# A change to a kernel

A Trainium2 kernel in raw Bass. Each change is traced through the code before it is run; then its result is given, and at the end why.

## The inputs

The reference program's inputs, by name, type and shape:

~~~text
dense_ctx: float32 [2048, 16]
ids: int32 [2048, 32]
tbl_0: float32 [12500, 64]
tbl_1: float32 [12500, 64]
tbl_2: float32 [12500, 64]
tbl_3: float32 [1250, 64]
tbl_4: float32 [12500, 64]
tbl_5: float32 [12500, 64]
tbl_6: float32 [12500, 64]
tbl_7: float32 [125000, 64]
tbl_8: float32 [12500, 64]
tbl_9: float32 [1250, 64]
tbl_10: float32 [1000, 64]
tbl_11: float32 [1000, 64]
tbl_12: float32 [1250, 64]
tbl_13: float32 [1000, 64]
tbl_14: float32 [1250, 64]
tbl_15: float32 [1250, 64]
tbl_16: float32 [1250, 64]
tbl_17: float32 [12500, 64]
tbl_18: float32 [1000, 64]
tbl_19: float32 [12500, 64]
tbl_20: float32 [12500, 64]
tbl_21: float32 [125000, 64]
tbl_22: float32 [1000, 64]
tbl_23: float32 [1250, 64]
tbl_24: float32 [1000, 64]
tbl_25: float32 [1250, 64]
tbl_26: float32 [1000, 64]
tbl_27: float32 [1000, 64]
tbl_28: float32 [12500, 64]
tbl_29: float32 [12500, 64]
tbl_30: float32 [1000, 64]
tbl_31: float32 [12500, 64]
W_top1: float32 [512, 512]
b_top1: float32 [512]
W_top2: float32 [512, 256]
b_top2: float32 [256]
W_top3: float32 [256, 1]
~~~

## The kernel

This version passes the check below.

~~~python
from contextlib import ExitStack
import numpy as np
import concourse.bass as bass
from concourse import mybir
BATCH, FIELDS, DIM, DENSE = 2048, 32, 64, 16
HIDDEN1, HIDDEN2 = 512, 256
P = 128
TILES = 2
SUPER = TILES * P
SUPERS = BATCH // SUPER
HALF = FIELDS // 2
QUAD = P // FIELDS
QUADS = SUPER // QUAD
BATCH_Q = 8
GRAM_BATCHES = QUADS // BATCH_Q
GROUP_F = 4
GROUPS = FIELDS // GROUP_F
CHUNKS = HALF // QUAD
OT1, OT2 = HIDDEN1 // P, HIDDEN2 // P
VOCAB = [12500, 12500, 12500, 1250, 12500, 12500, 12500, 125000, 12500, 1250, 1000, 1000, 1250, 1000, 1250, 1250,
         1250, 12500, 1000, 12500, 12500, 125000, 1000, 1250, 1000, 1250, 1000, 1000, 12500, 12500, 1000, 12500]
LOOKED_UP = sorted(range(FIELDS), key=lambda f: (VOCAB[f], f))[:12]
GATHERED = [f for f in range(FIELDS) if f not in LOOKED_UP]
SLOT_FIELD = LOOKED_UP + GATHERED
UNITS = len(LOOKED_UP)
LOOKED_GROUPS = UNITS // GROUP_F
TP = 125
SPAN = [VOCAB[f] // TP for f in LOOKED_UP]
SPAN_MAX = max(SPAN)
SPAN_AT = [sum(SPAN[:u]) for u in range(UNITS + 1)]
PARTS = 3
RING = 4
PIECES = 4
PIECE = UNITS // PIECES
UNITS_BEFORE = [(UNITS * k // GRAM_BATCHES, UNITS * (k + 1) // GRAM_BATCHES) for k in range(GRAM_BATCHES)][::-1]
UNITS_BEFORE = [(UNITS - b, UNITS - a) for a, b in UNITS_BEFORE]
LAYER1_BEFORE, LAYER2_BEFORE, LAYER3_BEFORE = (4, 5), 6, 7
EMPTY = 2 * GROUPS // 2
GRAM_EMPTY = 2
def slot_meaning():
    pair = {}
    for a in range(FIELDS):
        for b in range(a + 1, FIELDS):
            pair[a, b] = len(pair)
    rows = np.zeros((P, CHUNKS), np.int64)
    second = np.zeros((FIELDS, HALF), np.int32)
    for n in range(FIELDS):
        for j in range(HALF):
            second[n, j] = j <= n if n < HALF else n - HALF < j
            other = HALF + j if second[n, j] else j
            if n == HALF + j:
                row = len(pair) + j
            else:
                row = pair[tuple(sorted((SLOT_FIELD[n], SLOT_FIELD[other])))]
            rows[(j // CHUNKS) * FIELDS + n, j % CHUNKS] = row
    assert sorted(rows.ravel()) == list(range(HIDDEN1))
    return rows, np.tile(second, (QUAD, QUAD))
def build(nc, ids, tables, dense, w1, b1, w2, b2, w3, identity, second, looked_ids, row_numbers, out):
    fp32, i32, bf16, fp16 = mybir.dt.float32, mybir.dt.int32, mybir.dt.bfloat16, mybir.dt.float16
    ALU, ACT, AX = mybir.AluOpType, mybir.ActivationFunctionType, mybir.AxisListType
    ids_v = ids.rearrange("(s t p) f -> s p t f", t=TILES, p=P)
    ctx = ExitStack()
    with ctx:
        def sb(name, shape, dt):
            return ctx.enter_context(nc.sbuf_tensor(name, shape, dt))
        def ps(name, shape, dt):
            return ctx.enter_context(nc.psum_tensor(name, shape, dt))
        def sem(name):
            return ctx.enter_context(nc.semaphore(name))
        index = sb("index", [P, 2, TILES, FIELDS], i32)
        rows = sb("rows", [P, 2, FIELDS, TILES, DIM], fp32)
        emb_t = sb("emb_t", [P, P, FIELDS], fp32)
        folded = sb("folded", [P, 2, QUAD, HALF, QUADS], fp32)
        pairs = sb("pairs", [P, QUAD, CHUNKS, QUADS], fp32)
        h1 = sb("h1", [P, OT1, SUPER], fp32)
        h2 = sb("h2", [P, OT2, SUPER], fp32)
        y = sb("y", [1, BATCH], fp32)
        w1_sb = sb("w1_sb", [P, CHUNKS, HIDDEN1], fp32)
        w2_sb = sb("w2_sb", [P, OT1, HIDDEN2], fp32)
        w3_sb = sb("w3_sb", [P, OT2], fp32)
        b1_sb = sb("b1_sb", [P, OT1], fp32)
        b2_sb = sb("b2_sb", [P, OT2], fp32)
        ident_sb = sb("ident_sb", [P, P], fp32)
        second_sb = sb("second_sb", [P, QUAD * HALF], i32)
        split_sb = sb("split_sb", [TP, SPAN_AT[-1], PARTS, DIM], bf16)
        row_sb = sb("row_sb", [TP, SPAN_AT[-1]], fp32)
        ids32 = sb("ids32", [TP, UNITS, SUPER], i32)
        ids16 = sb("ids16", [TP, UNITS, SUPER], fp16)
        onehot = sb("onehot", [TP, RING, SPAN_MAX, SUPER], bf16)
        spare = [emb_t[0:TP].rearrange("p b f -> p (b f)"), folded[0:TP, 1].rearrange("p i j q -> p (i j q)")]
        per_spare = UNITS // 2
        whole = [spare[u // per_spare][:, (SPAN_AT[u] - SPAN_AT[u - u % per_spare]) * DIM:
                                       (SPAN_AT[u + 1] - SPAN_AT[u - u % per_spare]) * DIM] for u in range(UNITS)]
        residue = [h1[0:TP].rearrange("p o b -> p (o b)"), pairs[0:TP].rearrange("p i j q -> p (i j q)")]
        turn_ps = ps("turn_ps", [P, 2, GROUP_F, P], fp32)
        gram_ps = ps("gram_ps", [P, 2, TILES, BATCH_Q // TILES, 2, QUAD * HALF], fp32)
        mlp_ps = ps("mlp_ps", [P, 2, 2, SUPER], fp32)
        turn_bank = [turn_ps[:, 0], turn_ps[:, 1]] + [
            mlp_ps[:, h].rearrange("p a b -> p (a b)").rearrange("p (k b) -> p k b", k=GROUP_F) for h in range(2)]
        index_loaded = [sem("index_loaded_even"), sem("index_loaded_odd")]
        rows_landed = [[sem(f"rows_landed_{p}_{g}") for g in range(GROUPS)] for p in range(2)]
        weights_loaded = sem("weights_loaded")
        ident_loaded = sem("ident_loaded")
        second_loaded = sem("second_loaded")
        turned = sem("turned")
        turned_by_act = sem("turned_by_act")
        turned_by_dve = sem("turned_by_dve")
        gram_ready = sem("gram_ready")
        first_copied = sem("first_copied")
        second_copied = sem("second_copied")
        pairs_moved = sem("pairs_moved")
        dense_placed = sem("dense_placed")
        layer1_ready = sem("layer1_ready")
        h1_ready = sem("h1_ready")
        layer2_ready = sem("layer2_ready")
        h2_ready = sem("h2_ready")
        layer3_ready = sem("layer3_ready")
        y_ready = sem("y_ready")
        y_stored = sem("y_stored")
        whole_loaded = [sem(f"whole_loaded_{u}") for u in range(UNITS)]
        row_loaded = sem("row_loaded")
        ids32_loaded = sem("ids32_loaded")
        ids_converted = sem("ids_converted")
        high_split = sem("high_split")
        high_taken = sem("high_taken")
        middle_split = sem("middle_split")
        table_split = sem("table_split")
        onehot_ready = sem("onehot_ready")
        lookup_ready = sem("lookup_ready")
        looked_up = sem("looked_up")
        gathers_begun = sem("gathers_begun")
        folds_begun = sem("folds_begun")
        block = ctx.enter_context(nc.Block())
        ids_v = ids.rearrange("(s t p) f -> s p t f", t=TILES, p=P)
        WEIGHTS = 5
        @block.sync
        def _(sp):
            sp.dma_start(index[:, 0], ids_v[0]).then_inc(index_loaded[0], 16)
            sp.dma_start(index[:, 1], ids_v[1]).then_inc(index_loaded[1], 16)
            sp.dma_start(ids32[:], looked_ids[0:1].to_broadcast([TP, UNITS, SUPER])).then_inc(ids32_loaded, 16)
            sp.dma_start(row_sb[:], row_numbers).then_inc(row_loaded, 16)
            for u, f in enumerate(LOOKED_UP):
                sp.dma_start(whole[u], tables[f].rearrange("(p c) d -> p (c d)", p=TP)).then_inc(whole_loaded[u], 16)
            sp.dma_start(ident_sb[:], identity).then_inc(ident_loaded, 16)
            sp.dma_start(second_sb[:], second).then_inc(second_loaded, 16)
            for to, of in ((w1_sb, w1), (b1_sb, b1), (w2_sb, w2), (b2_sb, b2), (w3_sb, w3)):
                sp.dma_start(to[:], of).then_inc(weights_loaded, 16)
            def rearrange_pairs(s, parity):
                sp.wait_ge(second_copied, GRAM_EMPTY + GRAM_BATCHES * (s + 1))
                for i in range(QUAD):
                    for jq in range(QUAD):
                        sp.dma_start(pairs[FIELDS * jq:FIELDS * (jq + 1), i],
                                     folded[FIELDS * i:FIELDS * (i + 1), parity, i, CHUNKS * jq:CHUNKS * (jq + 1), :]
                                     ).then_inc(pairs_moved, 16)
                sp.wait_ge(pairs_moved, 16 * QUAD * QUAD * (s + 1))
                for jj in range(CHUNKS):
                    sp.dma_start(pairs[HALF + jj:P:FIELDS + CHUNKS, :, jj, :],
                                 dense[s].rearrange("(a b) (i q) -> b a i q", b=CHUNKS, i=QUAD)[jj]
                                 ).then_inc(dense_placed, 16)
            def refill_index(s, parity):
                sp.wait_ge(turned, GROUPS * (s - 1))
                sp.dma_start(index[:, parity], ids_v[s]).then_inc(index_loaded[parity], 16)
            def refill_ids32(s):
                sp.wait_ge(ids_converted, PIECES * s)
                sp.dma_start(ids32[:], looked_ids[bass.ds(s, 1)].to_broadcast([TP, UNITS, SUPER])
                             ).then_inc(ids32_loaded, 16)
            refill_ids32(1)
            with sp.Fori(0, SUPERS // 2 - 1) as pair:
                refill_index(2 * pair + 2, 0)
                refill_ids32(2 * pair + 2)
                rearrange_pairs(2 * pair, 0)
                refill_index(2 * pair + 3, 1)
                refill_ids32(2 * pair + 3)
                rearrange_pairs(2 * pair + 1, 1)
            rearrange_pairs(SUPERS - 2, 0)
            rearrange_pairs(SUPERS - 1, 1)
            sp.wait_ge(y_ready, 1 + SUPERS)
            sp.dma_start(out.rearrange("b o -> o b"), y[:]).then_inc(y_stored, 16)
            sp.wait_ge(y_stored, 16)
        @block.gpsimd
        def _(pool):
            def gather(s, parity, turn):
                pool.wait_ge(index_loaded[parity], 16 * (turn + 1))
                pool.wait_ge(turned_by_act, EMPTY + GROUPS // 2 * (s - 1))
                pool.wait_ge(turned_by_dve, EMPTY + GROUPS // 2 * (s - 1))
                pool.sem_inc(gathers_begun, 1)
                for slot in range(UNITS, FIELDS):
                    f = SLOT_FIELD[slot]
                    for t in range(TILES):
                        nc.gpsimd.indirect_dma_start(
                            rows[:, parity, slot, t, :], None, tables[f][:, :],
                            bass.IndirectOffsetOnAxis(index[:, parity, t, f:f + 1], 0),
                        ).then_inc(rows_landed[parity][slot // GROUP_F], 16)
            with pool.Fori(0, SUPERS // 2) as pair:
                gather(2 * pair, 0, pair)
                gather(2 * pair + 1, 1, pair)
        @block.tensor
        def _(pe):
            def transpose_group(s, parity, turn, g, mlp):
                if g == 0:
                    pe.wait_ge(looked_up, UNITS * (s + 1))
                if g >= LOOKED_GROUPS:
                    pe.wait_ge(rows_landed[parity][g], 16 * TILES * GROUP_F * (turn + 1))
                if g == 3 and mlp:
                    pe.wait_ge(y_ready, s)
                if g >= 4:
                    pe.wait_ge((turned_by_act, turned_by_dve)[g % 2],
                               EMPTY + GROUPS // 2 * s + g // 2 - 1)
                for k in range(GROUP_F):
                    last = nc.tensor.transpose(turn_bank[g % 4][:, k, :],
                                               rows[:, parity, GROUP_F * g + k].rearrange("p t d -> p (t d)"), ident_sb[:])
                last.then_inc(turned, 1)
            def look_up(s, u, first=False):
                n = UNITS * s + u
                if first:
                    pe.wait_ge(table_split, u + 1)
                if u >= 2:
                    pe.wait_ge(looked_up, n - 1)
                elif not first:
                    pe.wait_ge((turned_by_act, turned_by_dve)[u], EMPTY + GROUPS // 2 * s - 1)
                pe.wait_ge(onehot_ready, n + 1)
                for t in range(TILES):
                    for c in range(SPAN[u]):
                        last = nc.tensor.matmul(
                            turn_ps[:, u % 2].rearrange("p k b -> p (k b)")[:, t * PARTS * DIM:(t + 1) * PARTS * DIM],
                            onehot[:, u % RING, c, P * t:P * (t + 1)],
                            split_sb[:, SPAN_AT[u] + c].rearrange("p a d -> p (a d)"),
                            start=(c == 0), stop=(c == SPAN[u] - 1))
                last.then_inc(lookup_ready, 1)
            def gram_batch(s, k):
                pe.wait_ge(second_copied, GRAM_EMPTY + GRAM_BATCHES * s + k - 1)
                for u in range(BATCH_Q):
                    quad = BATCH_Q * k + u
                    t, q = u % TILES, (BATCH_Q * k + u) // TILES
                    e = emb_t[DIM * t:DIM * (t + 1), QUAD * q:QUAD * (q + 1), :]
                    last = nc.tensor.matmul(gram_ps[:, k % 2, t, u // TILES].rearrange("p h ij -> p (h ij)"),
                                            e.rearrange("p b f -> p (b f)"),
                                            e.rearrange("p b (h j) -> p h b j", h=2),
                                            start=True, stop=True)
                last.then_inc(gram_ready, 1)
            def layer1_tile(s, o):
                if o == 0:
                    pe.wait_ge(dense_placed, 16 * CHUNKS * (s + 1))
                if o == OT1 // 2:
                    pe.wait_ge(y_ready, s + 1)
                for jj in range(CHUNKS):
                    last = nc.tensor.matmul(mlp_ps[:, o // 2, o % 2, :], w1_sb[:, jj, P * o:P * (o + 1)],
                                            pairs[:, :, jj, :], start=(jj == 0), stop=(jj == CHUNKS - 1))
                if o % 2:
                    last.then_inc(layer1_ready, 1)
            def layer2(s):
                pe.wait_ge(h1_ready, OT1 * (s + 1))
                for o in range(OT2):
                    for k in range(OT1):
                        last = nc.tensor.matmul(mlp_ps[:, 0, o, :], w2_sb[:, k, P * o:P * (o + 1)], h1[:, k, :],
                                                start=(k == 0), stop=(k == OT1 - 1))
                last.then_inc(layer2_ready, 1)
            def layer3(s):
                pe.wait_ge(h2_ready, OT2 * (s + 1))
                for k in range(OT2):
                    last = nc.tensor.matmul(mlp_ps[0:1, 1, 0, :], w3_sb[:, k:k + 1], h2[:, k, :],
                                            start=(k == 0), stop=(k == OT2 - 1))
                last.then_inc(layer3_ready, 1)
            def step(s, parity, turn, mlp=True, ahead=True):
                for g in range(GROUPS):
                    transpose_group(s, parity, turn, g, mlp)
                for k in range(GRAM_BATCHES):
                    if ahead:
                        for u in range(*UNITS_BEFORE[k]):
                            look_up(s + 1, u)
                    if k == 0:
                        pe.wait_ge(turned_by_act, EMPTY + GROUPS // 2 * (s + 1))
                        pe.wait_ge(turned_by_dve, EMPTY + GROUPS // 2 * (s + 1))
                    if mlp and k in LAYER1_BEFORE:
                        for o in range(OT1 // 2):
                            layer1_tile(s - 1, OT1 // 2 * LAYER1_BEFORE.index(k) + o)
                    if mlp and k == LAYER2_BEFORE:
                        layer2(s - 1)
                    if mlp and k == LAYER3_BEFORE:
                        layer3(s - 1)
                    gram_batch(s, k)
            for u in range(UNITS):
                look_up(0, u, first=True)
            pe.wait_ge(ident_loaded, 16)
            step(0, 0, 0, mlp=False)
            pe.wait_ge(weights_loaded, 16 * WEIGHTS)
            with pe.Fori(0, SUPERS // 2 - 1) as pair:
                step(2 * pair + 1, 1, pair)
                step(2 * pair + 2, 0, pair + 1)
            step(SUPERS - 1, 1, SUPERS // 2 - 1, ahead=False)
            for o in range(OT1):
                layer1_tile(SUPERS - 1, o)
            layer2(SUPERS - 1)
            layer3(SUPERS - 1)
        def drain_turned(engine, copy, done, s, g):
            engine.wait_ge(turned, GROUPS * s + g + 1)
            copy(emb_t[:, :, GROUP_F * g:GROUP_F * (g + 1)].rearrange("p b f -> p f b"),
                 turn_bank[g % 4]).then_inc(done, 1)
        def part(u, which):
            return split_sb[:, SPAN_AT[u]:SPAN_AT[u + 1], which, :]
        def table_rows(u, flat):
            return flat[:, 0:SPAN[u] * DIM].rearrange("p (c d) -> p c d", d=DIM)
        @block.scalar
        def _(act):
            act.sem_inc(turned_by_act, EMPTY)
            def layer1_half(s, half):
                act.wait_ge(layer1_ready, 2 * s + half + 1)
                for o in (2 * half, 2 * half + 1):
                    nc.scalar.activation(h1[:, o, :], mlp_ps[:, half, o % 2, :], ACT.Relu,
                                         bias=b1_sb[:, o:o + 1]).then_inc(h1_ready, 1)
            def convert(s, piece):
                if piece == 0:
                    act.wait_ge(ids32_loaded, 16 * (s + 1))
                us = slice(PIECE * piece, PIECE * (piece + 1))
                nc.scalar.copy(ids16[:, us, :], ids32[:, us, :]).then_inc(ids_converted, 1)
            def layer2_drain(s):
                act.wait_ge(layer2_ready, s + 1)
                for o in range(OT2):
                    nc.scalar.activation(h2[:, o, :], mlp_ps[:, 0, o, :], ACT.Relu,
                                         bias=b2_sb[:, o:o + 1]).then_inc(h2_ready, 1)
            def step(s, parity, mlp=True, ahead=True):
                for half in range(2):
                    for g in (4 * half, 4 * half + 2):
                        drain_turned(act, nc.scalar.copy, turned_by_act, s, g)
                        if ahead and half == 0:
                            convert(s + 1, g // 2)
                for k in range(GRAM_BATCHES):
                    if mlp and k in LAYER1_BEFORE:
                        layer1_half(s - 1, LAYER1_BEFORE.index(k))
                    if mlp and k == LAYER2_BEFORE:
                        layer2_drain(s - 1)
                    if ahead and k in (1, 2):
                        convert(s + 1, k + 1)
                    act.wait_ge(gram_ready, GRAM_BATCHES * s + k + 1)
                    nc.scalar.copy(folded[:, parity, :, :, BATCH_Q * k:BATCH_Q * (k + 1)].rearrange("p i j (q t) -> p t q (i j)", t=TILES),
                                   gram_ps[:, k % 2, :, :, 0, :]).then_inc(first_copied, 1)
            def high(u):
                act.wait_ge(whole_loaded[u], 16)
                nc.scalar.copy(part(u, 0), table_rows(u, whole[u])).then_inc(high_split, 1)
            def middle(u):
                act.wait_ge(high_taken, u + 1)
                nc.scalar.copy(part(u, 1), table_rows(u, residue[u % 2])).then_inc(middle_split, 1)
            high(0)
            for piece in range(PIECES):
                convert(0, piece)
            for u in range(UNITS):
                if u + 1 < UNITS:
                    high(u + 1)
                middle(u)
            step(0, 0, mlp=False)
            act.wait_ge(weights_loaded, 16 * WEIGHTS)
            with act.Fori(0, SUPERS // 2 - 1) as pair:
                step(2 * pair + 1, 1)
                step(2 * pair + 2, 0)
            step(SUPERS - 1, 1, ahead=False)
            layer1_half(SUPERS - 1, 0)
            layer1_half(SUPERS - 1, 1)
            layer2_drain(SUPERS - 1)
        @block.vector
        def _(dve):
            dve.sem_inc(turned_by_dve, EMPTY)
            dve.sem_inc(second_copied, GRAM_EMPTY)
            dve.sem_inc(y_ready, 1)
            def layer3_drain(s):
                dve.wait_ge(layer3_ready, s + 1)
                nc.vector.tensor_copy(y[:, bass.ds(s * SUPER, SUPER)].rearrange("o (t q i) -> o i q t", i=QUAD, t=TILES),
                                      mlp_ps[0:1, 1, 0, :].rearrange("o (i q t) -> o i q t", i=QUAD, t=TILES)).then_inc(y_ready, 1)
            def make_onehot(s, u):
                dve.wait_ge(ids_converted, PIECES * s + u // PIECE + 1)
                for c in range(SPAN[u]):
                    last = nc.vector.tensor_scalar(onehot[:, u % RING, c, :], ids16[:, u, :],
                                                   row_sb[:, SPAN_AT[u] + c:SPAN_AT[u] + c + 1], None, ALU.is_equal)
                last.then_inc(onehot_ready, 1)
            def add_parts(s, u, parity):
                dve.wait_ge(lookup_ready, UNITS * s + u + 1)
                nc.vector.reduce_sum(
                    rows[:, parity, u, :, :],
                    turn_ps[:, u % 2].rearrange("p k b -> p (k b)")[:, 0:TILES * PARTS * DIM]
                    .rearrange("p (t a d) -> p t d a", t=TILES, a=PARTS), AX.X).then_inc(looked_up, 1)
            def step(s, parity, mlp=True, ahead=True):
                for g in range(1, GROUPS, 2):
                    drain_turned(dve, nc.vector.tensor_copy, turned_by_dve, s, g)
                    if ahead:
                        make_onehot(s + 1, g // 2)
                for k in range(GRAM_BATCHES):
                    if ahead:
                        for u in range(*UNITS_BEFORE[k]):
                            add_parts(s + 1, u, 1 - parity)
                            if u + RING < UNITS:
                                make_onehot(s + 1, u + RING)
                    if mlp and k == LAYER3_BEFORE:
                        layer3_drain(s - 1)
                    dve.wait_ge(first_copied, GRAM_BATCHES * s + k + 1)
                    dve.sem_inc(folds_begun, 1)
                    nc.vector.copy_predicated(
                        folded[:, parity, :, :, BATCH_Q * k:BATCH_Q * (k + 1)].rearrange("p i j (q t) -> p t q (i j)", t=TILES),
                        second_sb[:].unsqueeze(1).unsqueeze(1).to_broadcast([P, TILES, BATCH_Q // TILES, QUAD * HALF]),
                        gram_ps[:, k % 2, :, :, 1, :]).then_inc(second_copied, 1)
            def take_high(u):
                if u >= 2:
                    dve.wait_ge(table_split, u - 1)
                dve.wait_ge(high_split, u + 1)
                nc.vector.tensor_tensor(table_rows(u, residue[u % 2]), table_rows(u, whole[u]), part(u, 0),
                                        ALU.subtract).then_inc(high_taken, 1)
            def low(u):
                dve.wait_ge(middle_split, u + 1)
                nc.vector.tensor_tensor(part(u, 2), table_rows(u, residue[u % 2]), part(u, 1),
                                        ALU.subtract).then_inc(table_split, 1)
            dve.wait_ge(row_loaded, 16)
            take_high(0)
            for u in range(UNITS):
                if u >= RING:
                    add_parts(0, u - RING, 0)
                make_onehot(0, u)
                if u + 1 < UNITS:
                    take_high(u + 1)
                low(u)
            for u in range(UNITS - RING, UNITS):
                add_parts(0, u, 0)
            dve.wait_ge(second_loaded, 16)
            step(0, 0, mlp=False)
            with dve.Fori(0, SUPERS // 2 - 1) as pair:
                step(2 * pair + 1, 1)
                step(2 * pair + 2, 0)
            step(SUPERS - 1, 1, ahead=False)
            layer3_drain(SUPERS - 1)
def kernel(**inputs):
    import concourse.bacc as bacc
    from concourse.bass_utils import run_bass_kernel_spmd
    nc = bacc.Bacc("TRN2", target_bir_lowering=False, num_devices=1)
    arrays = {}
    def given(name, a):
        a = np.ascontiguousarray(a)
        arrays[name] = a
        return nc.dram_tensor(name, a.shape, mybir.dt.from_np(a.dtype), kind="ExternalInput").ap()
    rows, second = slot_meaning()
    x = {k: np.asarray(v) for k, v in inputs.items()}
    ids = given("ids", x["ids"])
    tables = [given(f"tbl_{f}", x[f"tbl_{f}"]) for f in range(FIELDS)]
    dense = given("dense", x["dense_ctx"].reshape(SUPERS, TILES, P // QUAD, QUAD, DENSE).transpose(0, 4, 3, 2, 1)
                  .reshape(SUPERS, DENSE, SUPER))
    w1 = given("w1", x["W_top1"][rows])
    b1 = given("b1", x["b_top1"].reshape(OT1, P).T)
    w2 = given("w2", x["W_top2"].reshape(OT1, P, HIDDEN2).transpose(1, 0, 2))
    b2 = given("b2", x["b_top2"].reshape(OT2, P).T)
    w3 = given("w3", x["W_top3"].reshape(OT2, P).T)
    identity = given("identity", np.eye(P, dtype=np.float32))
    second = given("second", second)
    looked_ids = given("looked_ids", x["ids"][:, LOOKED_UP].reshape(SUPERS, SUPER, UNITS).transpose(0, 2, 1))
    row_numbers = given("row_numbers", np.concatenate(
        [np.arange(TP * n, dtype=np.float32).reshape(TP, n) for n in SPAN], axis=1))
    out = nc.dram_tensor("out", (BATCH, 1), mybir.dt.float32, kind="ExternalOutput").ap()
    build(nc, ids, tables, dense, w1, b1, w2, b2, w3, identity, second, looked_ids, row_numbers, out)
    return run_bass_kernel_spmd(nc, [arrays], core_ids=[0]).results[0]["out"]
~~~

## The check

Each version is built for the chip and then run in the instruction-level simulator with its race detector on. The run must end, and the outputs must be finite and agree with the reference within bounds. A version can fail by a data race, a semaphore race, a deadlock, NaN or inf, wrong values, a read of memory that it has not written, or a refusal by the build. The simulator fills memory that was never written with NaN and refuses most reads of bytes that still belong to an earlier tile.

## Change 1, to the kernel above

~~~diff
--- before.py
+++ after.py
@@ -23,20 +23,23 @@
 GATHERED = [f for f in range(FIELDS) if f not in LOOKED_UP]
 SLOT_FIELD = LOOKED_UP + GATHERED
 UNITS = len(LOOKED_UP)
-LOOKED_GROUPS = UNITS // GROUP_F
+GATHERS_IN = [sum(slot >= UNITS for slot in range(g * GROUP_F, (g + 1) * GROUP_F)) for g in range(GROUPS)]
 TP = 125
 SPAN = [VOCAB[f] // TP for f in LOOKED_UP]
 SPAN_MAX = max(SPAN)
+assert max(VOCAB[f] for f in LOOKED_UP) < 2048
 SPAN_AT = [sum(SPAN[:u]) for u in range(UNITS + 1)]
 PARTS = 3
 RING = 4
-PIECES = 4
-PIECE = UNITS // PIECES
+PIECES = [(0, 3), (3, 6), (6, 9), (9, UNITS)]
+PIECE_OF = [p for p, (a, b) in enumerate(PIECES) for _ in range(a, b)]
 UNITS_BEFORE = [(UNITS * k // GRAM_BATCHES, UNITS * (k + 1) // GRAM_BATCHES) for k in range(GRAM_BATCHES)][::-1]
 UNITS_BEFORE = [(UNITS - b, UNITS - a) for a, b in UNITS_BEFORE]
+SP_MOVES = 3
 LAYER1_BEFORE, LAYER2_BEFORE, LAYER3_BEFORE = (4, 5), 6, 7
 EMPTY = 2 * GROUPS // 2
 GRAM_EMPTY = 2
+Y_EMPTY = 2
 def slot_meaning():
     pair = {}
     for a in range(FIELDS):
@@ -55,7 +58,7 @@
             rows[(j // CHUNKS) * FIELDS + n, j % CHUNKS] = row
     assert sorted(rows.ravel()) == list(range(HIDDEN1))
     return rows, np.tile(second, (QUAD, QUAD))
-def build(nc, ids, tables, dense, w1, b1, w2, b2, w3, identity, second, looked_ids, row_numbers, out):
+def build(nc, ids, tables, dense, w1, b1, w2, b2, w3, identity, second, looked_ids, first_rows, out):
     fp32, i32, bf16, fp16 = mybir.dt.float32, mybir.dt.int32, mybir.dt.bfloat16, mybir.dt.float16
     ALU, ACT, AX = mybir.AluOpType, mybir.ActivationFunctionType, mybir.AxisListType
     ids_v = ids.rearrange("(s t p) f -> s p t f", t=TILES, p=P)
@@ -71,7 +74,7 @@
         rows = sb("rows", [P, 2, FIELDS, TILES, DIM], fp32)
         emb_t = sb("emb_t", [P, P, FIELDS], fp32)
         folded = sb("folded", [P, 2, QUAD, HALF, QUADS], fp32)
-        pairs = sb("pairs", [P, QUAD, CHUNKS, QUADS], fp32)
+        pairs = sb("pairs", [P, 2, QUAD, CHUNKS, QUADS], fp32)
         h1 = sb("h1", [P, OT1, SUPER], fp32)
         h2 = sb("h2", [P, OT2, SUPER], fp32)
         y = sb("y", [1, BATCH], fp32)
@@ -83,15 +86,15 @@
         ident_sb = sb("ident_sb", [P, P], fp32)
         second_sb = sb("second_sb", [P, QUAD * HALF], i32)
         split_sb = sb("split_sb", [TP, SPAN_AT[-1], PARTS, DIM], bf16)
-        row_sb = sb("row_sb", [TP, SPAN_AT[-1]], fp32)
+        first_sb = sb("first_sb", [TP, len(PIECES)], fp32)
         ids32 = sb("ids32", [TP, UNITS, SUPER], i32)
-        ids16 = sb("ids16", [TP, UNITS, SUPER], fp16)
+        place = sb("place", [TP, UNITS, SUPER], fp16)
         onehot = sb("onehot", [TP, RING, SPAN_MAX, SUPER], bf16)
         spare = [emb_t[0:TP].rearrange("p b f -> p (b f)"), folded[0:TP, 1].rearrange("p i j q -> p (i j q)")]
         per_spare = UNITS // 2
         whole = [spare[u // per_spare][:, (SPAN_AT[u] - SPAN_AT[u - u % per_spare]) * DIM:
                                        (SPAN_AT[u + 1] - SPAN_AT[u - u % per_spare]) * DIM] for u in range(UNITS)]
-        residue = [h1[0:TP].rearrange("p o b -> p (o b)"), pairs[0:TP].rearrange("p i j q -> p (i j q)")]
+        residue = [h1[0:TP].rearrange("p o b -> p (o b)"), pairs[0:TP, 0].rearrange("p i j q -> p (i j q)")]
         turn_ps = ps("turn_ps", [P, 2, GROUP_F, P], fp32)
         gram_ps = ps("gram_ps", [P, 2, TILES, BATCH_Q // TILES, 2, QUAD * HALF], fp32)
         mlp_ps = ps("mlp_ps", [P, 2, 2, SUPER], fp32)
@@ -109,6 +112,7 @@
         first_copied = sem("first_copied")
         second_copied = sem("second_copied")
         pairs_moved = sem("pairs_moved")
+        moved_by_pool = sem("moved_by_pool")
         dense_placed = sem("dense_placed")
         layer1_ready = sem("layer1_ready")
         h1_ready = sem("h1_ready")
@@ -118,7 +122,7 @@
         y_ready = sem("y_ready")
         y_stored = sem("y_stored")
         whole_loaded = [sem(f"whole_loaded_{u}") for u in range(UNITS)]
-        row_loaded = sem("row_loaded")
+        first_loaded = sem("first_loaded")
         ids32_loaded = sem("ids32_loaded")
         ids_converted = sem("ids_converted")
         high_split = sem("high_split")
@@ -133,35 +137,39 @@
         block = ctx.enter_context(nc.Block())
         ids_v = ids.rearrange("(s t p) f -> s p t f", t=TILES, p=P)
         WEIGHTS = 5
+        def move_cells(engine, i, jq, parity):
+            return engine.dma_start(pairs[FIELDS * jq:FIELDS * (jq + 1), parity, i],
+                                    folded[FIELDS * i:FIELDS * (i + 1), parity, i, CHUNKS * jq:CHUNKS * (jq + 1), :])
         @block.sync
         def _(sp):
             sp.dma_start(index[:, 0], ids_v[0]).then_inc(index_loaded[0], 16)
             sp.dma_start(index[:, 1], ids_v[1]).then_inc(index_loaded[1], 16)
-            sp.dma_start(ids32[:], looked_ids[0:1].to_broadcast([TP, UNITS, SUPER])).then_inc(ids32_loaded, 16)
-            sp.dma_start(row_sb[:], row_numbers).then_inc(row_loaded, 16)
+            sp.dma_start(first_sb[:], first_rows).then_inc(first_loaded, 16)
             for u, f in enumerate(LOOKED_UP):
                 sp.dma_start(whole[u], tables[f].rearrange("(p c) d -> p (c d)", p=TP)).then_inc(whole_loaded[u], 16)
+                if u == 1:
+                    sp.dma_start(ids32[:], looked_ids[0:1].to_broadcast([TP, UNITS, SUPER])).then_inc(ids32_loaded, 16)
             sp.dma_start(ident_sb[:], identity).then_inc(ident_loaded, 16)
             sp.dma_start(second_sb[:], second).then_inc(second_loaded, 16)
             for to, of in ((w1_sb, w1), (b1_sb, b1), (w2_sb, w2), (b2_sb, b2), (w3_sb, w3)):
                 sp.dma_start(to[:], of).then_inc(weights_loaded, 16)
-            def rearrange_pairs(s, parity):
+            def rearrange_pairs(s, parity, own=QUAD):
                 sp.wait_ge(second_copied, GRAM_EMPTY + GRAM_BATCHES * (s + 1))
-                for i in range(QUAD):
+                for i in range(own):
                     for jq in range(QUAD):
-                        sp.dma_start(pairs[FIELDS * jq:FIELDS * (jq + 1), i],
-                                     folded[FIELDS * i:FIELDS * (i + 1), parity, i, CHUNKS * jq:CHUNKS * (jq + 1), :]
-                                     ).then_inc(pairs_moved, 16)
-                sp.wait_ge(pairs_moved, 16 * QUAD * QUAD * (s + 1))
+                        move_cells(sp, i, jq, parity).then_inc(pairs_moved, 16)
+                sp.wait_ge(pairs_moved, 16 * QUAD * QUAD * s + 16 * QUAD * own)
+                if own < QUAD:
+                    sp.wait_ge(moved_by_pool, 16 * QUAD * (QUAD - own))
                 for jj in range(CHUNKS):
-                    sp.dma_start(pairs[HALF + jj:P:FIELDS + CHUNKS, :, jj, :],
+                    sp.dma_start(pairs[HALF + jj:P:FIELDS + CHUNKS, parity, :, jj, :],
                                  dense[s].rearrange("(a b) (i q) -> b a i q", b=CHUNKS, i=QUAD)[jj]
                                  ).then_inc(dense_placed, 16)
             def refill_index(s, parity):
                 sp.wait_ge(turned, GROUPS * (s - 1))
                 sp.dma_start(index[:, parity], ids_v[s]).then_inc(index_loaded[parity], 16)
             def refill_ids32(s):
-                sp.wait_ge(ids_converted, PIECES * s)
+                sp.wait_ge(ids_converted, len(PIECES) * s)
                 sp.dma_start(ids32[:], looked_ids[bass.ds(s, 1)].to_broadcast([TP, UNITS, SUPER])
                              ).then_inc(ids32_loaded, 16)
             refill_ids32(1)
@@ -173,8 +181,8 @@
                 refill_ids32(2 * pair + 3)
                 rearrange_pairs(2 * pair + 1, 1)
             rearrange_pairs(SUPERS - 2, 0)
-            rearrange_pairs(SUPERS - 1, 1)
-            sp.wait_ge(y_ready, 1 + SUPERS)
+            rearrange_pairs(SUPERS - 1, 1, own=SP_MOVES)
+            sp.wait_ge(y_ready, Y_EMPTY + SUPERS)
             sp.dma_start(out.rearrange("b o -> o b"), y[:]).then_inc(y_stored, 16)
             sp.wait_ge(y_stored, 16)
         @block.gpsimd
@@ -194,15 +202,19 @@
             with pool.Fori(0, SUPERS // 2) as pair:
                 gather(2 * pair, 0, pair)
                 gather(2 * pair + 1, 1, pair)
+            pool.wait_ge(second_copied, GRAM_EMPTY + GRAM_BATCHES * SUPERS)
+            for i in range(SP_MOVES, QUAD):
+                for jq in range(QUAD):
+                    move_cells(pool, i, jq, 1).then_inc(moved_by_pool, 16)
         @block.tensor
         def _(pe):
-            def transpose_group(s, parity, turn, g, mlp):
+            def transpose_group(s, parity, turn, g):
                 if g == 0:
                     pe.wait_ge(looked_up, UNITS * (s + 1))
-                if g >= LOOKED_GROUPS:
-                    pe.wait_ge(rows_landed[parity][g], 16 * TILES * GROUP_F * (turn + 1))
-                if g == 3 and mlp:
-                    pe.wait_ge(y_ready, s)
+                if GATHERS_IN[g]:
+                    pe.wait_ge(rows_landed[parity][g], 16 * TILES * GATHERS_IN[g] * (turn + 1))
+                if g == 3:
+                    pe.wait_ge(y_ready, Y_EMPTY + s - 1)
                 if g >= 4:
                     pe.wait_ge((turned_by_act, turned_by_dve)[g % 2],
                                EMPTY + GROUPS // 2 * s + g // 2 - 1)
@@ -238,14 +250,14 @@
                                             e.rearrange("p b (h j) -> p h b j", h=2),
                                             start=True, stop=True)
                 last.then_inc(gram_ready, 1)
-            def layer1_tile(s, o):
+            def layer1_tile(s, o, parity):
                 if o == 0:
                     pe.wait_ge(dense_placed, 16 * CHUNKS * (s + 1))
                 if o == OT1 // 2:
-                    pe.wait_ge(y_ready, s + 1)
+                    pe.wait_ge(y_ready, Y_EMPTY + s)
                 for jj in range(CHUNKS):
                     last = nc.tensor.matmul(mlp_ps[:, o // 2, o % 2, :], w1_sb[:, jj, P * o:P * (o + 1)],
-                                            pairs[:, :, jj, :], start=(jj == 0), stop=(jj == CHUNKS - 1))
+                                            pairs[:, parity, :, jj, :], start=(jj == 0), stop=(jj == CHUNKS - 1))
                 if o % 2:
                     last.then_inc(layer1_ready, 1)
             def layer2(s):
@@ -263,7 +275,7 @@
                 last.then_inc(layer3_ready, 1)
             def step(s, parity, turn, mlp=True, ahead=True):
                 for g in range(GROUPS):
-                    transpose_group(s, parity, turn, g, mlp)
+                    transpose_group(s, parity, turn, g)
                 for k in range(GRAM_BATCHES):
                     if ahead:
                         for u in range(*UNITS_BEFORE[k]):
@@ -273,7 +285,7 @@
                         pe.wait_ge(turned_by_dve, EMPTY + GROUPS // 2 * (s + 1))
                     if mlp and k in LAYER1_BEFORE:
                         for o in range(OT1 // 2):
-                            layer1_tile(s - 1, OT1 // 2 * LAYER1_BEFORE.index(k) + o)
+                            layer1_tile(s - 1, OT1 // 2 * LAYER1_BEFORE.index(k) + o, 1 - parity)
                     if mlp and k == LAYER2_BEFORE:
                         layer2(s - 1)
                     if mlp and k == LAYER3_BEFORE:
@@ -287,11 +299,12 @@
             with pe.Fori(0, SUPERS // 2 - 1) as pair:
                 step(2 * pair + 1, 1, pair)
                 step(2 * pair + 2, 0, pair + 1)
-            step(SUPERS - 1, 1, SUPERS // 2 - 1, ahead=False)
-            for o in range(OT1):
-                layer1_tile(SUPERS - 1, o)
-            layer2(SUPERS - 1)
-            layer3(SUPERS - 1)
+            step(SUPERS - 1, 1, SUPERS // 2 - 1, mlp=False, ahead=False)
+            for s in (SUPERS - 2, SUPERS - 1):
+                for o in range(OT1):
+                    layer1_tile(s, o, s % 2)
+                layer2(s)
+                layer3(s)
         def drain_turned(engine, copy, done, s, g):
             engine.wait_ge(turned, GROUPS * s + g + 1)
             copy(emb_t[:, :, GROUP_F * g:GROUP_F * (g + 1)].rearrange("p b f -> p f b"),
@@ -311,8 +324,9 @@
             def convert(s, piece):
                 if piece == 0:
                     act.wait_ge(ids32_loaded, 16 * (s + 1))
-                us = slice(PIECE * piece, PIECE * (piece + 1))
-                nc.scalar.copy(ids16[:, us, :], ids32[:, us, :]).then_inc(ids_converted, 1)
+                us = slice(*PIECES[piece])
+                nc.scalar.activation(place[:, us, :], ids32[:, us, :], ACT.Identity,
+                                     bias=first_sb[:, piece:piece + 1]).then_inc(ids_converted, 1)
             def layer2_drain(s):
                 act.wait_ge(layer2_ready, s + 1)
                 for o in range(OT2):
@@ -341,35 +355,38 @@
                 act.wait_ge(high_taken, u + 1)
                 nc.scalar.copy(part(u, 1), table_rows(u, residue[u % 2])).then_inc(middle_split, 1)
             high(0)
-            for piece in range(PIECES):
+            high(1)
+            act.wait_ge(first_loaded, 16)
+            for piece in range(len(PIECES)):
                 convert(0, piece)
             for u in range(UNITS):
-                if u + 1 < UNITS:
-                    high(u + 1)
                 middle(u)
+                if u + 2 < UNITS:
+                    high(u + 2)
             step(0, 0, mlp=False)
             act.wait_ge(weights_loaded, 16 * WEIGHTS)
             with act.Fori(0, SUPERS // 2 - 1) as pair:
                 step(2 * pair + 1, 1)
                 step(2 * pair + 2, 0)
-            step(SUPERS - 1, 1, ahead=False)
-            layer1_half(SUPERS - 1, 0)
-            layer1_half(SUPERS - 1, 1)
-            layer2_drain(SUPERS - 1)
+            step(SUPERS - 1, 1, mlp=False, ahead=False)
+            for s in (SUPERS - 2, SUPERS - 1):
+                layer1_half(s, 0)
+                layer1_half(s, 1)
+                layer2_drain(s)
         @block.vector
         def _(dve):
             dve.sem_inc(turned_by_dve, EMPTY)
             dve.sem_inc(second_copied, GRAM_EMPTY)
-            dve.sem_inc(y_ready, 1)
+            dve.sem_inc(y_ready, Y_EMPTY)
             def layer3_drain(s):
                 dve.wait_ge(layer3_ready, s + 1)
                 nc.vector.tensor_copy(y[:, bass.ds(s * SUPER, SUPER)].rearrange("o (t q i) -> o i q t", i=QUAD, t=TILES),
                                       mlp_ps[0:1, 1, 0, :].rearrange("o (i q t) -> o i q t", i=QUAD, t=TILES)).then_inc(y_ready, 1)
             def make_onehot(s, u):
-                dve.wait_ge(ids_converted, PIECES * s + u // PIECE + 1)
+                dve.wait_ge(ids_converted, len(PIECES) * s + PIECE_OF[u] + 1)
                 for c in range(SPAN[u]):
-                    last = nc.vector.tensor_scalar(onehot[:, u % RING, c, :], ids16[:, u, :],
-                                                   row_sb[:, SPAN_AT[u] + c:SPAN_AT[u] + c + 1], None, ALU.is_equal)
+                    last = nc.vector.tensor_scalar(onehot[:, u % RING, c, :], place[:, u, :],
+                                                   float(c), None, ALU.is_equal)
                 last.then_inc(onehot_ready, 1)
             def add_parts(s, u, parity):
                 dve.wait_ge(lookup_ready, UNITS * s + u + 1)
@@ -378,10 +395,11 @@
                     turn_ps[:, u % 2].rearrange("p k b -> p (k b)")[:, 0:TILES * PARTS * DIM]
                     .rearrange("p (t a d) -> p t d a", t=TILES, a=PARTS), AX.X).then_inc(looked_up, 1)
             def step(s, parity, mlp=True, ahead=True):
-                for g in range(1, GROUPS, 2):
+                for g, units in ((1, (0,)), (3, (1,)), (5, ()), (7, (2, 3))):
                     drain_turned(dve, nc.vector.tensor_copy, turned_by_dve, s, g)
-                    if ahead:
-                        make_onehot(s + 1, g // 2)
+                    for u in units:
+                        if ahead:
+                            make_onehot(s + 1, u)
                 for k in range(GRAM_BATCHES):
                     if ahead:
                         for u in range(*UNITS_BEFORE[k]):
@@ -406,7 +424,6 @@
                 dve.wait_ge(middle_split, u + 1)
                 nc.vector.tensor_tensor(part(u, 2), table_rows(u, residue[u % 2]), part(u, 1),
                                         ALU.subtract).then_inc(table_split, 1)
-            dve.wait_ge(row_loaded, 16)
             take_high(0)
             for u in range(UNITS):
                 if u >= RING:
@@ -422,7 +439,8 @@
             with dve.Fori(0, SUPERS // 2 - 1) as pair:
                 step(2 * pair + 1, 1)
                 step(2 * pair + 2, 0)
-            step(SUPERS - 1, 1, ahead=False)
+            step(SUPERS - 1, 1, mlp=False, ahead=False)
+            layer3_drain(SUPERS - 2)
             layer3_drain(SUPERS - 1)
 def kernel(**inputs):
     import concourse.bacc as bacc
@@ -447,8 +465,7 @@
     identity = given("identity", np.eye(P, dtype=np.float32))
     second = given("second", second)
     looked_ids = given("looked_ids", x["ids"][:, LOOKED_UP].reshape(SUPERS, SUPER, UNITS).transpose(0, 2, 1))
-    row_numbers = given("row_numbers", np.concatenate(
-        [np.arange(TP * n, dtype=np.float32).reshape(TP, n) for n in SPAN], axis=1))
+    first_rows = given("first_rows", np.stack([-SPAN[a] * np.arange(TP, dtype=np.float32) for a, _ in PIECES], axis=1))
     out = nc.dram_tensor("out", (BATCH, 1), mybir.dt.float32, kind="ExternalOutput").ap()
-    build(nc, ids, tables, dense, w1, b1, w2, b2, w3, identity, second, looked_ids, row_numbers, out)
+    build(nc, ids, tables, dense, w1, b1, w2, b2, w3, identity, second, looked_ids, first_rows, out)
     return run_bass_kernel_spmd(nc, [arrays], core_ids=[0]).results[0]["out"]
~~~

### Trace

1. Hunks in order.
- Constants: `LOOKED_GROUPS` becomes `GATHERS_IN`; `PIECES` becomes a list with `PIECE_OF`; `SP_MOVES = 3` and `Y_EMPTY = 2` are new.
- `pairs` gains a parity axis; `row_sb` becomes `first_sb` [125, 4]; `ids16` becomes `place`; `residue[1]` is `pairs[0:TP, 0]`.
- Semaphores: `moved_by_pool` is new; `first_loaded` replaces `row_loaded`.
- SP: `first_sb` loads early, `ids32` after table 1; `rearrange_pairs` takes `own`; the last call has `own=3`.
- Pool: four `move_cells` DMAs after its loop.
- PE: `y_ready` thresholds shift, `layer1_tile` takes a parity, and step 7 runs without mlp, with layers of 6 and 7 in the tail.
- ACT: `convert` is Identity with a bias, `high` runs two ahead, and the tail covers 6 and 7.
- DVE: one-hots compare with `float(c)`, are spread differently over groups 1, 3, 5, 7, and the tail has two drains.
- Host: `first_rows` replaces `row_numbers`.

2. Space. Bytes per partition: index 512, rows 32768, emb_t 16384, folded 32768, pairs 8192, h1 4096, h2 2048, y 8192, w1 8192, w2 4096, small weights 32, identity 512, second 256, split 102·384 = 39168, first 16, ids32 12288, place 6144, onehot 20480. The total is 196144, against about 208 KiB. It fits. PSUM is unchanged.

3. Is the lookup arithmetic the same? The nine vocabularies of 1000 come first, then three of 1250, so `SPAN` is 8 nine times and 10 three times. The pieces (0,3), (3,6), (6,9), (9,12) have spans 8, 8, 8, 10, uniform inside each piece, so one bias column per piece is right. A table partition p holds rows p·SPAN + c, and `place` is id − SPAN·p, so `place == c` exactly for the owner. Values lie between −1240 and 1249, which fp16 holds exactly. A foreign partition gives a value below 0 or at least SPAN, so it never matches c in 0..SPAN−1.

4. Operands. `ACT.Identity` takes int32 SBUF input [125, 3, 256], fp16 output and an fp32 [125, 1] bias. The Trainium skill gives ACTIVATE as func(scale·in + bias) with a per-partition pointer bias. `float(c)` is an fp32 immediate, which VectorE accepts. `first_sb` is read only by ACT, after `act.wait_ge(first_loaded, 16)`. DVE no longer reads any row constant, so dropping its `row_loaded` wait is closed.

5. Prologue order: can ACT and DVE stall? ACT runs high 0, high 1, four converts, then middle(u), high(u+2). DVE runs take_high(0), then per u: from u=4 on `add_parts` of u−4, then onehot, take_high(u+1), low(u). At u=0, take_high(1) needs `high_split` 2, already given; low(0) needs middle(0), which needs `high_taken` 1. At u=5, take_high(6) needs `high_split` 7, from high(6), issued after middle(4), which low(4) has already consumed. At u=11 only middle(11), needing `high_taken` 12, remains. Take_high(u) waits `table_split` u−1, so low(u−2) has released the residue. No cycle.
   `ids32` now loads after table 1 on the SP queue without an intervening wait, so convert(0) gets it.

6. One-hot placement in a step. The calls are u=0 after g=1, u=1 after g=3, u=2 and 3 after g=7: units 0..3 in order, so `onehot_ready` counts n+1 as before. Unit 3 needs `4(s+1)+2` conversions; ACT makes piece 1 after its g=2 drain, ahead of g=7. PE asks for unit 0 of s+1 only at k=0, after all transposes are issued, so DVE's drain of g=7 needs nothing from the one-hots. Slots: unit 2 reuses the slot of unit 10, whose lookup DVE awaited in `add_parts`. Could `place` be overwritten early? convert(s+1, 0) follows the g=0 drain, which follows `looked_up` 12(s+1), which follows every one-hot of s. Closed.

7. `y_ready`. Initial value is 2, and each drain adds 1. At g=3 the wait is s+1: s=0 waits 1; s=4 waits 5, so drains 0..2; s=7 waits 8, so drains 0..5. Drain 5 runs in DVE step 6 at k=7. That matches the last use of the mlp half 1 by layer3(5). `layer1_tile` o=2 waits 2+s, so drains up to s−1. SP waits 10 = 2+8. All increments are from DVE, in its order.

8. Tail on PE, ACT and DVE. Step 7 waits for all turned drains at k=0, so both mlp banks are free for layer1(6). Its half 1 waits 8, met. ACT half 0 waits `layer1_ready` 13, half 1 waits 14, giving `h1_ready` 28 = 4·7 for layer2(6). Layer3(6) waits `h2_ready` 14, so ACT has left mlp half 0 before layer1_tile(7, 0) writes it. Layer1_tile(7, 2) waits `y_ready` 9, which needs drain 6; DVE performs it directly after step 7. Does ACT overwrite `h1` under layer2(6)? `layer1_ready` 15 comes from a PE matmul after layer2(6), and the Trainium skill states that matmuls complete in program order. The `h2` chain is the same, through `layer2_ready` 8.

9. `pairs` reuse. Since layer1(6) moved behind gram 7, a single buffer would be overwritten by rearrange(7). Now rearrange(7) writes parity 1, last read by layer1(5) in step 6, and waits `second_copied` 66, behind gram 63 on PE. Rearrange(6) writes parity 0 after step 6, while layer1(4) ran in step 5. Readers: `1 - parity` in step s is the parity of s−1; the tail uses 6%2=0 and 7%2=1. For `folded`, step 7 writes parity 1 after layer1(5) awaited `dense_placed`, which follows the moves of 5; rearrange(6) reads parity 0. Residue in `pairs[:, 0]` ends long before rearrange(0).

10. Pool's moves. Pool waits `second_copied` 66, all of it, then copies i=3 for jq 0..3, raising `moved_by_pool` to 64. SP moves i=0..2, 12 DMAs, and waits 1792+192 = 1984, then 64. The regions are disjoint in the i axis. The dense placement covers i=3 too, so it needs Pool's completion: `sp.wait_ge(moved_by_pool, 16 * QUAD * (QUAD - own))` demands the full count, which the Trainium skill names as the only value that means landed. PE then waits `dense_placed` 512. Does Pool wait on anything that SP's tail holds? No: second_copied 66 depends on PE step 7, which needs rearrange only up to 5. A plain DMA from Pool is legal, with 1 KiB runs, few descriptors.

11. SP loop: refill thresholds use `len(PIECES)` = 4, the old value. `GATHERS_IN` is 0, 0, 0, then 4, so `rows_landed` waits 32(turn+1), unchanged.

12. Nothing remains open. The riskiest new access is Pool's write to `pairs[:, 1, 3]` beside SP's dense overwrite; the full `moved_by_pool` wait closes it. The forecast is a pass, with residual doubt only about builder acceptance.

Verdict before the run: it passes the check (chance of passing: 91 in 100).

### Result

The version failed with a semaphore race.

~~~text
SemaphoreRace: SP (I-249) increments semaphore 129:dense_placed from 448 to 464 and is not ordered after PE (I-2130)'s wait for it >= 448, which can be met by SP (I-230) (incremented it to 400), SP (I-231) (incremented it to 416), SP (I-232) (incremented it to 432), SP (I-233) (incremented it to 448) and also by SP (I-231) (incremented it to 416), SP (I-232) (incremented it to 432), SP (I-233) (incremented it to 448) and this update: on hardware the wait may pass after either.
~~~

## Trying a fix

PE's wait for `dense_placed` >= 448 is `layer1_tile(6, 0)`: 16·4·7. SP's I-230 to I-233 are the four dense DMAs of step 6, raising 384 to 448; I-249 is the first of step 7. Layer 1 of 6 used to run inside step 7 before gram batch 4, so `second_copied` 66 ordered SP's last placement after PE's wait. `step(SUPERS - 1, 1, SUPERS // 2 - 1, mlp=False, ahead=False)` puts the wait behind all grams. SP also never waits for the step 6 placements, so an increment of step 7 can stand in for one of them. A repair can order the step 7 increments after the four counted. An SP wait for 448 before its last dense loop does so and keeps the new tail; earlier rounds keep their gram ordering.

~~~diff
--- before.py
+++ after.py
@@ -162,4 +162,5 @@
                 if own < QUAD:
                     sp.wait_ge(moved_by_pool, 16 * QUAD * (QUAD - own))
+                    sp.wait_ge(dense_placed, 16 * CHUNKS * s)
                 for jj in range(CHUNKS):
                     sp.dma_start(pairs[HALF + jj:P:FIELDS + CHUNKS, parity, :, jj, :],
~~~

Only `rearrange_pairs(7)` takes the branch, where `16 * CHUNKS * s` is 448, exactly the sum of seven finished rounds. Its dense DMAs are then issued after every increment that PE's wait counts. The awaited DMAs are already issued and need nothing from PE, so no deadlock arises. Pool's moves, `h1_ready`, `layer1_ready` and `y_ready` recount cleanly, each compute count being raised by one engine in order. The remaining risk is a second fault hidden in the tail or prologue. Chance of passing: 90 in 100.

The patched version passed the check.

The run confirms that the `dense_placed` race is gone and no second fault showed; the patched version was not run on a chip. The patch cures the fault. It gives up at most an overlap between the dense placements of superblocks 6 and 7. The same wait could stand before the cell moves, holding those back too. "before gram batch 4" fits PE's wait and half of that layer 1; the other half ran before batch 5.

## Why change 1 failed

The deciding rule is the checker's: an increment that a wait did not count is safe when it is ordered after the wait, or after the increments that the wait counted. Before the change the first kind of order protected these lines, through the gram batches that followed PE's wait.

The Trainium skill's DMA page says completion is not FIFO per issuing engine and describes stale reads when DMAs in flight share a semaphore; that this pair harms a chip does not follow from it (not run).

The trace in hindsight. Step 10 closed the dense count with "PE then waits `dense_placed` 512". That is the wait for superblock 7; the one for 6, at 448, was never examined. Step 9 had noticed that "layer1(6) moved behind gram 7" but followed only the bytes of `pairs` and `folded`, not the counter `dense_placed`. Step 8 likewise traced the tail through `y_ready`, `layer1_ready`, `h1_ready`, `h2_ready` and `layer2_ready` and skipped this wait.

Step 10 even cited the full-count rule, for `moved_by_pool`, which has one set of increments. Step 12's "Nothing remains open" therefore fails.

Step 11 also has a wrong number: `16 * TILES * GATHERS_IN[g]` is 128 per turn, not 32, though its conclusion that the threshold is unchanged holds.

To carry over. When a consumer's wait is moved later and its buffer doubled, check whether the producer can now issue the next batch of DMAs on the same semaphore both before that wait passes and before all the increments that it counts have arrived; if it can, the second buffer needs its own semaphore or an ordering wait.
